# Re-weighting how the row-max score tiles are spread over the attention steps of a turn

A Trainium2 kernel in raw Bass, reviewed for correctness before it was run.

## The reference

~~~python
import numpy as np
import jax
import jax.numpy as jnp
def _softmax(x, axis=-1):
    return jax.nn.softmax(x, axis=axis)
def _gelu(x):
    return jax.nn.gelu(x, approximate=True)
def _silu(x):
    return jax.nn.silu(x)
def _sigmoid(x):
    return jax.nn.sigmoid(x)
def _layernorm(x, axis=-1, eps=1e-05):
    m = jnp.mean(x, axis=axis, keepdims=True)
    v = jnp.var(x, axis=axis, keepdims=True)
    return (x - m) / jnp.sqrt(v + eps)
def _scatter_add(tgt, idx, src, axis=0):
    return tgt.at[idx].add(src)
def _segment_sum(src, seg, n):
    return jax.ops.segment_sum(src, seg, n)
kernel_name = 'mk_macaron_d1_jaxref_r4_e17090'
def setup_inputs(seed: int=0):
    np.random.seed(seed)
    _w = jnp.asarray
    def _L0_attn_setup():
        import jax, jax.numpy as jnp
        import numpy as np
        H = 16
        def _alibi_slopes(n):
            start = 2.0 ** (-2.0 ** (-(np.log2(n) - 3)))
            return np.array([start * start ** i for i in range(n)], dtype=np.float32)
        key = jax.random.key(seed)
        ks = jax.random.split(key, 6)
        B, L, C = (2, 512, 256)
        scale = 0.02
        return {'q': jax.random.normal(ks[0], (B, L, C), dtype=jnp.float32), 'Wq': jax.random.normal(ks[1], (C, C), dtype=jnp.float32) * scale, 'Wk': jax.random.normal(ks[2], (C, C), dtype=jnp.float32) * scale, 'Wv': jax.random.normal(ks[3], (C, C), dtype=jnp.float32) * scale, 'Wo': jax.random.normal(ks[4], (C, C), dtype=jnp.float32) * scale, 'bo': jax.random.normal(ks[5], (C,), dtype=jnp.float32) * scale}
    _L0_attn_in = _L0_attn_setup()
    def _L0_ffn_setup():
        import jax, jax.numpy as jnp
        import numpy as np
        DIM = 256
        HIDDEN = 768
        SCALE = 1.0 / 127.0
        def _dequant(w_int, dtype):
            return w_int.astype(dtype) * jnp.asarray(SCALE, dtype)
        key = jax.random.key(seed)
        k_x, k_g, k_u, k_d = jax.random.split(key, 4)
        x = jax.random.normal(k_x, (4, 512, DIM), dtype=jnp.float32)
        w_gate = jax.random.randint(k_g, (HIDDEN, DIM), -127, 128, dtype=jnp.int32)
        w_up = jax.random.randint(k_u, (HIDDEN, DIM), -127, 128, dtype=jnp.int32)
        w_down = jax.random.randint(k_d, (DIM, HIDDEN), -127, 128, dtype=jnp.int32)
        return {'x': x, 'w_gate': w_gate, 'w_up': w_up, 'w_down': w_down}
    _L0_ffn_in = _L0_ffn_setup()
    _d = {'L0_attn_q': _L0_attn_in['q'], 'L0_attn_Wq': _L0_attn_in['Wq'], 'L0_attn_Wk': _L0_attn_in['Wk'], 'L0_attn_Wv': _L0_attn_in['Wv'], 'L0_attn_Wo': _L0_attn_in['Wo'], 'L0_attn_bo': _L0_attn_in['bo'], 'L0_ffn_w_gate': _L0_ffn_in['w_gate'], 'L0_ffn_w_up': _L0_ffn_in['w_up'], 'L0_ffn_w_down': _L0_ffn_in['w_down']}
    _x0 = _d['L0_attn_q']
    _d['L0_attn_q'] = jax.random.normal(jax.random.fold_in(jax.random.key(seed), 1), (8, 512, 256), dtype=_x0.dtype)
    del _x0
    return _d
def reference(L0_attn_q, L0_attn_Wq, L0_attn_Wk, L0_attn_Wv, L0_attn_Wo, L0_attn_bo, L0_ffn_w_gate, L0_ffn_w_up, L0_ffn_w_down):
    def _L0_attn_ref(q, Wq, Wk, Wv, Wo, bo):
        import jax, jax.numpy as jnp
        import numpy as np
        H = 16
        def _alibi_slopes(n):
            start = 2.0 ** (-2.0 ** (-(np.log2(n) - 3)))
            return np.array([start * start ** i for i in range(n)], dtype=np.float32)
        B, L, C = q.shape
        D = C // H
        inv_sqrt_d = jnp.asarray(D, q.dtype) ** (-0.5)
        def proj(x, W):
            return (x @ W.T).reshape(B, L, H, D).transpose(0, 2, 1, 3)
        qh, kh, vh = (proj(q, Wq), proj(q, Wk), proj(q, Wv))
        pos = jnp.arange(L)
        rel = jnp.abs(pos[None, :] - pos[:, None]).astype(q.dtype)
        slopes = jnp.asarray(_alibi_slopes(H), dtype=q.dtype)
        bias = (-slopes)[:, None, None] * rel
        scores = jnp.einsum('bhld,bhsd->bhls', qh, kh) * inv_sqrt_d + bias[None]
        attn = jax.nn.softmax(scores, axis=-1)
        out = jnp.einsum('bhls,bhsd->bhld', attn, vh)
        out = out.transpose(0, 2, 1, 3).reshape(B, L, C)
        return out @ Wo.T + bo
    def _L0_ffn_ref(x, w_gate, w_up, w_down):
        import jax, jax.numpy as jnp
        import numpy as np
        DIM = 256
        HIDDEN = 768
        SCALE = 1.0 / 127.0
        def _dequant(w_int, dtype):
            return w_int.astype(dtype) * jnp.asarray(SCALE, dtype)
        wg = _dequant(w_gate, x.dtype)
        wu = _dequant(w_up, x.dtype)
        wd = _dequant(w_down, x.dtype)
        gate = jnp.einsum('bsd,hd->bsh', x, wg)
        up = jnp.einsum('bsd,hd->bsh', x, wu)
        h = jax.nn.silu(gate) * up
        return jnp.einsum('bsh,dh->bsd', h, wd)
    x = L0_attn_q
    x = x + 0.5 * _L0_ffn_ref(_layernorm(x, axis=-1), L0_ffn_w_gate, L0_ffn_w_up, L0_ffn_w_down)
    x = x + _L0_attn_ref(_layernorm(x, axis=-1), L0_attn_Wq, L0_attn_Wk, L0_attn_Wv, L0_attn_Wo, L0_attn_bo)
    x = x + 0.5 * _L0_ffn_ref(_layernorm(x, axis=-1), L0_ffn_w_gate, L0_ffn_w_up, L0_ffn_w_down)
    return x
_drawn_inputs = setup_inputs
def setup_inputs(seed=0):
    import zlib
    import numpy as np
    out = dict(_drawn_inputs(seed))
    spreads = {}
    factors = {'L0_attn_Wq': 35.652,
     'L0_attn_Wk': 35.332,
     'L0_attn_Wv': 34.73,
     'L0_attn_Wo': 34.803,
     'L0_attn_bo': 64.0}
    for name, (base, spread) in spreads.items():
        noise = np.random.default_rng([zlib.crc32(name.encode()), seed]).standard_normal(out[name].shape)
        drawn = base * np.exp(spread * noise) if base else spread * noise
        out[name] = jnp.asarray(drawn.astype(out[name].dtype))
    for name, factor in factors.items():
        out[name] = (out[name] * factor).astype(out[name].dtype)
    return out
~~~

## The kernel before

This version passed the check below.

Parts that the change does not touch are left out, as marked.

~~~python
from contextlib import ExitStack
import numpy as np
import concourse.bass as bass
from concourse import mybir
F32 = mybir.dt.float32
F32R = mybir.dt.float32r
I32 = mybir.dt.int32
ALU = mybir.AluOpType
ACT = mybir.ActivationFunctionType
P = 128
B, L, C = 8, 512, 256
H, D = 16, 16
FF = 768
TT = L // P
KC = C // P
FT = FF // P
QH = 4
NQ = H // QH
STEPS = 2 * TT
SEG = 64
NSEG = L // SEG
ROW_BIAS = 4 * D
ROW_MAX = ROW_BIAS + 4 * NSEG
ROWS = ROW_MAX + 2
PUTS = 16 * 4
DEQ = float(np.float32(1.0 / 127.0))
EXACT = 4096.0
EPS = 1e-5
MAGIC = float(0x5F3759DF)
NEWTON = 3
LINKS = 3 + 3 * NEWTON
LN_OPS = TT + TT + LINKS
def slopes():
    start = 2.0 ** (-2.0 ** (-(np.log2(H) - 3)))
    return np.array([start * start ** i for i in range(H)], dtype=np.float32)
def hi_lo(a):
    a = np.asarray(a, np.float32)
    u = a.view(np.uint32)
    hi = ((u + 0x7FF + ((u >> 12) & 1)) & np.uint32(0xFFFFF000)).view(np.float32)
    return hi, a - hi
def tables():
    s = slopes()
    pos = np.arange(L, dtype=np.float64)
    centre = SEG * np.arange(NSEG) + (SEG - 1) / 2
    inside = (np.arange(L)[None, :] // SEG) == np.arange(NSEG)[:, None]
    one = inside.astype(np.float32)
    off = np.where(inside, pos[None, :] - centre[:, None], 0.0).astype(np.float32)
    qb = np.zeros((4 * NSEG, H, L), np.float32)
    for h in range(H):
        a_hi, a_lo = hi_lo(one * s[h])
        b_hi, b_lo = hi_lo(off * s[h])
        qb[:, h] = np.concatenate([a_hi, a_lo, b_hi, b_lo])
    dist = (-np.abs(pos[None, :] - centre[:, None])).astype(np.float32)
    sign = np.sign(pos[None, :] - centre[:, None]).astype(np.float32)
    kb = np.concatenate([dist, dist, sign, sign, np.ones((2, L), np.float32)])
    j, i = np.arange(P)[:, None], np.arange(P)[None, :]
    t = SEG * (i // SEG) + (SEG - 1) / 2
    over = (i // SEG == j // SEG) & ((i > t) == (j > t)) & (np.abs(i - t) > np.abs(j - t))
    excess = np.where(over, 2.0 * np.abs(i - j), 0.0)
    diag = np.exp(-s.astype(np.float64)[None, :, None] * excess[:, None, :]).astype(np.float32)
    return {"q_bias": qb, "k_bias": kb, "diag_table": diag, "eye_table": np.eye(P, dtype=np.float32)}
FILLS = {
    (0, 3): "heads3_prev", (0, 5): "max1", (0, 6): "xt0_next", (0, 7): "xt1_next",
    (1, 1): "turn1_prev", (1, 2): "qk0_next", (1, 3): "qk1_next", (1, 5): "heads0", (1, 6): "max2",
    (1, 7): "qk2_next",
    (2, 1): "qk3_next", (2, 2): "v0_next", (2, 3): "heads1", (2, 5): "max3", (2, 6): "v1_next",
    (2, 7): "out0_prev",
    (3, 1): "out1_prev", (3, 3): "heads2", (3, 5): "max0_next", (3, 7): "turn0",
}
ALL_FILLS = list(FILLS.values())
FILLS_BEFORE = ["qk0_next", "qk1_next", "qk2_next", "qk3_next", "v0_next", "v1_next", "max0_next"]
FIRST_FILLS = [f for f in ALL_FILLS if not f.endswith("_prev")]
LAST_FILLS = [f for f in ALL_FILLS if not f.endswith("_next") or f.startswith("xt")]
TAIL_FILLS = ["heads3_prev", "turn1_prev", "out0_prev", "out1_prev"]
WEIGHT_SCORES, WEIGHT_VALUES = 2, 4.4
WEIGHTS = {"heads": 2, "max": 2, "turn": 2, "xt": 2, "qk": 6, "v": 6, "out": 6}
MAX_TILES = 2 * NQ * STEPS
MAX_LEAD = 28
def pieces(n, s):
    if s % 2 == 0:
        return ("scores", "half0", "half1")
    if (n, s - 1) in FILLS:
        return ("scores", "values", "half0", "half1")
    return ("scores", "half0", "half1", "values")
def spread_tiles():
    def weight(n, s, piece):
        if piece.startswith("half"):
            return WEIGHTS[FILLS[n, s].split("_")[0][:-1]] / 2 if (n, s) in FILLS else 0
        return WEIGHT_SCORES if piece == "scores" else WEIGHT_VALUES
    steps = [(n, s) for n in range(NQ) for s in range(STEPS)]
    whole = sum(weight(n, s, piece) for n, s in steps for piece in pieces(n, s))
    done, made, out = 0.0, 0, {}
    for n, s in steps:
        out[n, s] = []
        for piece in pieces(n, s):
            done += weight(n, s, piece)
            until = int(MAX_TILES * done / whole + 1e-6)
            out[n, s].append(until - made)
            made = until
    assert made == MAX_TILES
    return out
TILES_AT = spread_tiles()
SPLIT, HEADS, OUT = ("xt", "qk", "turn"), ("heads",), ("out",)
STAGED = SPLIT + HEADS + OUT
def count_before(b, name, kinds):
    def of(fills):
        return len([f for f in fills if f.startswith(kinds)])
    def at(fills):
        return of(fills[:fills.index(name)])
    if isinstance(b, int):
        if b < 0:
            return at(FILLS_BEFORE)
        if b == 0:
            return of(FILLS_BEFORE) + at(FIRST_FILLS)
        if b >= B - 1:
            until = of(FILLS_BEFORE) + of(FIRST_FILLS) + (B - 2) * of(ALL_FILLS)
            return until + (at(LAST_FILLS) if b == B - 1 else of(LAST_FILLS) + at(TAIL_FILLS))
    return b * of(ALL_FILLS) + (of(FILLS_BEFORE) + of(FIRST_FILLS) - of(ALL_FILLS) + at(ALL_FILLS))
def fill_no(b, name):
    return count_before(b, name, ("",))
def slot_of(b, name):
    assert len([f for f in ALL_FILLS if f.startswith(STAGED)]) % 2 == 0
    return count_before(b if isinstance(b, int) else 1, name, STAGED) % 2
def two_before(b, name):
    def of(fills):
        return [f for f in fills if f.startswith(STAGED)]
    if isinstance(b, int) and b < 0:
        fills, earlier = of(FILLS_BEFORE), []
    elif isinstance(b, int) and b == 0:
        fills, earlier = of(FIRST_FILLS), of(FILLS_BEFORE)
    elif isinstance(b, int) and b == B - 1:
        fills, earlier = of(LAST_FILLS), of(ALL_FILLS)
    elif isinstance(b, int) and b >= B:
        fills, earlier = TAIL_FILLS, of(LAST_FILLS)
    else:
        fills, earlier = of(ALL_FILLS), of(ALL_FILLS)
        assert of(FIRST_FILLS)[-2:] == earlier[-2:]
    i = fills.index(name)
    if i >= 2:
        return b, fills[i - 2]
    return (b - 1, earlier[i - 2]) if earlier else None
def build_program(nc, d_x, d_wgu, d_wdn, d_watt, d_bo, d_qb, d_kb, d_diag, d_eye, d_out):
    d_parts = nc.dram_tensor("parts_scratch", (NQ, 2, QH * D, 4, L), F32).ap()
    with ExitStack() as ctx:
        def sem(name):
            return ctx.enter_context(nc.semaphore(name))
        cursor = [-(-nc.sbuf_base // 32) * 32]
        def sb(name, shape, dt=F32, at=None):
            size = 4 * int(np.prod(shape[1:]))
            offset = cursor[0] if at is None else at
            if at is None:
                cursor[0] += -(-size // 32) * 32
            assert offset + size <= nc.sbuf_usable_end
            return nc.alloc_sbuf_tensor_at(name, shape, dt, offset=offset)
        def here():
            return cursor[0]
        x_sb = sb("x_sb", [P, B * TT * C])
        wgu_r = sb("wgu_r", [P, KC, 2 * FF], F32R, at=here())
        wgu = sb("wgu", [P, KC, 2 * FF])
        wdn_r = sb("wdn_r", [P, FT, C], F32R, at=here())
        wdn = sb("wdn", [P, FT, C])
        wqkv = sb("wqkv", [P, 2, KC, 3 * C], F32R)
        wo = sb("wo", [P, 2, KC, C], F32R)
        bo = sb("bo", [P, C])
        eye = sb("eye", [P, P])
        diag = sb("diag", [P, H, P])
        q_aug = sb("q_aug", [P, H, L], F32R)
        wgu_i = sb("wgu_i", [P, KC, 2 * FF], I32, at=here())
        wdn_i = sb("wdn_i", [P, FT, C], I32, at=here() + 4 * KC * 2 * FF)
        k_aug = sb("k_aug", [P, H, L], F32R)
        v_aug = sb("v_aug", [P, TT, H, 2 * D])
        xn = sb("xn", [P, TT, C])
        xnt = sb("xnt", [P, 2, KC, L], F32R)
        row_max = sb("row_max", [P, 2, TT, QH])
        max_in = sb("max_in", [P, TT, 2 * QH])
        den = sb("den", [P, 2, TT, QH, 1])
        stats = sb("stats", [P, TT, 6])
        mean_var = sb("mean_var", [P, TT, 2])
        var = sb("var", [P, TT])
        rstd = sb("rstd", [P, TT])
        newton = sb("newton", [P, TT])
        w_max = sb("w_max", [P, 3])
        w_top = sb("w_top", [P, 1])
        beyond = sb("beyond", [P, 1], I32)
        own = here()
        hid = sb("hid", [P, 2, L])
        hid_r = sb("hid_r", [P, 2, FT, L], F32R)
        gated = sb("gated", [P, 2, L])
        w_att = sb("w_att", [P, KC, 4 * C])
        cursor[0] = own
        probs = sb("probs", [P, 2, QH, L])
        parts = sb("parts", [P, 2, 2, 2, L], F32R)
        v_new = sb("v_new", [P, TT, C])
        heads_t = sb("heads_t", [P, L])
        heads = sb("heads", [P, TT, C])
        att_t = sb("att_t", [P, 2, KC, L], F32R)
        max_row = sb("max_row", [2 * QH, L], F32R)
        stage = sb("stage", [P, 2, L])
        ps = ctx.enter_context(nc.psum_tensor("ps", [P, 8, L], F32))
        scores_at, max_at, pv, misc = 0, 4, ps[:, 6, :], ps[:, 7, :]
        gate_at, up_at, turn_at, y_at = 0, 2, 4, 6
        misc_tiles = misc.rearrange("p (t c) -> p t c", t=2)
        x_in = [sem(f"x_loaded{b}") for b in range(B)]
        gu_in, dn_in, eye_in, watt_in, att_in, aug_in, stored = (
            sem(n) for n in ("gu_in", "dn_in", "eye_in", "watt_in", "att_in", "aug_in", "stored"))
        w_ready, w_seen, w_reduced, beyond_ready = (sem(n) for n in ("w_ready", "w_seen", "w_reduced", "beyond_ready"))
        watt_hi, watt_ready, w_general = sem("watt_hi"), sem("watt_ready"), sem("w_general")
        ln_step, xn_ready = sem("ln_step"), sem("xn_ready")
        ffn = [{n: sem(f"{n}_{w}") for n in ("turned", "xnt_ready", "gate_done", "up_done", "gated_ready",
                                             "hid_ready", "hid_hi", "hid_lo", "xnt_hi", "y_done", "y_used")} for w in ("a", "c")]
        ones_set, bo_added = sem("ones_set"), sem("bo_added")
        filled, drained = sem("filled"), sem("drained")
        split_hi = sem("split_hi")
        done = {kinds: sem(f"{kinds[0]}_done") for kinds in (SPLIT, HEADS, OUT)}
        def wait_done(eng, b, name):
            kinds = next(k for k in done if name.startswith(k))
            eng.wait_ge(done[kinds], count_before(b, name, kinds) + 1)
        s1_done, s1_used = sem("s1_done"), sem("s1_used")
        neg_hi, neg_ready = sem("neg_hi"), sem("neg_ready")
        aug_done = [sem(f"aug_done{n}") for n in range(NQ)]
        parts_out = sem("parts_out")
        max_moved = sem("max_moved")
        st_done, exp_done, fixed = sem("st_done"), sem("exp_done"), sem("fixed")
        pv_done, heads_t_ready, den_ready, v_ready = (sem(n) for n in ("pv_done", "heads_t_ready", "den_ready", "v_ready"))
        block = ctx.enter_context(nc.Block())
        def wait(eng, s, value):
            if not (isinstance(value, int) and value <= 0):
                eng.wait_ge(s, value)
        def turns(eng, body):
            body(0)
            with eng.Fori(1, B - 1) as b:
                body(b)
            body(B - 1)
        def first(b):
            return isinstance(b, int) and b == 0
        def last(b):
            return isinstance(b, int) and b == B - 1
        def fills_of(b):
            return FIRST_FILLS if first(b) else LAST_FILLS if last(b) else ALL_FILLS
        def x_of(b, tile, n=1):
            at = b * (TT * C) + tile * C
            return x_sb[:, bass.ds(at, n * C)]
        def fill_parts(b, name):
            base = name.split("_")[0]
            seq = b + 1 if name.endswith("_next") else b - 1 if name.endswith("_prev") else b
            return seq, base[:-1], int(base[-1])
        def hi_and_lo(name):
            base = name.split("_")[0]
            kind, part = base[:-1], int(base[-1])
            if kind == "qk":
                return parts[:, part // 2, part % 2, 0, :], parts[:, part // 2, part % 2, 1, :]
            to = xnt if kind == "xt" else att_t
            return to[:, 0, part, :], to[:, 1, part, :]
        @block.sync
        def _(sp):
            sp.dma_start(x_sb[:, 0:TT * C], d_x[0]).then_inc(x_in[0], 16)
            sp.dma_start(wgu_i[:], d_wgu.rearrange("(k p) n -> p k n", p=P)).then_inc(gu_in, 16)
            sp.dma_start(eye[:], d_eye).then_inc(eye_in, 16)
            sp.dma_start(wdn_i[:], d_wdn.rearrange("(k p) n -> p k n", p=P)).then_inc(dn_in, 16)
            for b in range(1, B):
                sp.dma_start(x_sb[:, b * TT * C:(b + 1) * TT * C], d_x[b]).then_inc(x_in[b], 16)
                if b == 1:
                    sp.dma_start(w_att[:], d_watt.rearrange("(k p) n -> p k n", p=P)).then_inc(watt_in, 16)
            sp.dma_start(bo[:], d_bo.to_broadcast([P, C])).then_inc(att_in, 16)
            sp.dma_start(diag[:], d_diag).then_inc(att_in, 16)
            def put_parts(quad):
                these = slice((quad % 2) * QH * D, (quad % 2 + 1) * QH * D)
                for is_k in range(2):
                    for twice in range(2):
                        rows = slice(twice, 4, 2) if is_k else slice(2 * twice, 2 * twice + 2)
                        sp.dma_start(d_parts[quad, is_k, :, rows, :], parts[these, quad // 2, is_k, :, :].bitcast(F32)
                                     ).then_inc(parts_out, 16)
            def get_rows(quad, count):
                sp.wait_ge(parts_out, PUTS * count)
                for is_k, aug in ((0, q_aug), (1, k_aug)):
                    sp.dma_start(aug[0:ROW_BIAS, quad * QH:(quad + 1) * QH, :].bitcast(F32),
                                 d_parts[quad, is_k].rearrange("(h d) r t -> (d r) h t", h=QH)
                                 ).then_inc(aug_done[quad], 16)
            for quad in range(NQ):
                wait_done(sp, -1, f"qk{2 * (quad // 2) + 1}_next")
                put_parts(quad)
                get_rows(quad, quad + 1)
            def turn(b):
                for n in range(NQ):
                    if not last(b):
                        if n == 0:
                            wait_done(sp, b, "qk1_next")
                            put_parts(0)
                        elif n == 1:
# ... lines 290 to 294 left out
                        sp.wait_ge(st_done, b * (NQ * STEPS) + (n + 1) * STEPS)
                        get_rows(n, NQ * (b + 1) + (n + 1 if n < 2 else NQ))
            turns(sp, turn)
            def store(b):
# ... lines 299 to 304 left out
        def _(pool):
# ... lines 306 to 323 left out
            def place_v(b, quad):
# ... lines 325 to 327 left out
                ).then_inc(v_ready, 1)
            def split(b, name):
                hi, lo = hi_and_lo(name)
                pool.wait_ge(split_hi, count_before(b, name, SPLIT) + 1)
# ... lines 332 to 339 left out
            def take(b, name):
                if name.startswith(SPLIT):
                    split(b, name)
                elif name.startswith("out"):
                    add_out(b, name)
# ... lines 345 to 355 left out
            def turn(b):
                for n in range(NQ):
                    for s in range(STEPS):
# ... lines 359 to 373 left out
                        if not last(b):
# ... lines 375 to 379 left out
                            if (n, s) == (3, 4):
                                place_v(b + 1, 2)
                        name = FILLS.get((n, s))
                        if name in fills_of(b):
                            take(b, name)
# ... lines 385 to 389 left out
        def _(act):
# ... lines 391 to 419 left out
            def drain(b, name):
# ... lines 421 to 423 left out
                if kind in STAGED:
# ... lines 425 to 427 left out
                    nc.scalar.activation(stage[:, slot_of(b, name), :], misc, ACT.Copy,
                                         scale=D ** -0.5 if kind == "qk" and part % 2 == 0 else 1.0
                                         ).then_inc(drained, 1)
                    if kind in SPLIT:
# ... lines 432 to 452 left out
            def turn(b):
                for n in range(NQ):
                    for s in range(STEPS):
# ... lines 456 to 463 left out
                        nc.scalar.activation(probs[:, kt % 2, 2 * pair:2 * pair + 2, :], ps[:, at:at + 2, :],
                                             ACT.Exp).then_inc(exp_done, 1)
                        name = FILLS.get((n, s))
                        if name in fills_of(b):
                            drain(b, name)
# ... lines 469 to 474 left out
        def _(dve):
# ... lines 476 to 480 left out
            def ln_links(no, which):
                for link in which:
# ... lines 483 to 494 left out
                    elif link % 3 == 1:
                        ins = nc.vector.tensor_tensor(newton[:, :], newton[:, :], var[:, :], ALU.mult)
                    else:
                        ins = nc.vector.scalar_tensor_tensor(rstd[:, :], newton[:, :], 1.5, rstd[:, :],
                                                             ALU.add, ALU.mult)
# ... lines 500 to 517 left out
            def ffn_turn(w, b):
                s = ffn[w]
                then = (2 * w * B + b + 1, b + 1) if not last(b) else (B, 0) if w == 0 else None
                for f in range(FT):
                    dve.wait_ge(s["gated_ready"], FT * b + f + 1)
# ... lines 523 to 607 left out
            def turn(b):
                then = (2 * B, 0) if last(b) else (B + b + 1, b + 1)
                made = 0
                for n in range(NQ):
                    for s in range(STEPS):
# ... lines 613 to 639 left out
                        elif (n, s) == (0, 5):
                            ln_apply(*then, (3,))
                        name = FILLS.get((n, s))
                        if name in fills_of(b) and name.startswith(HEADS):
                            divide(b, name)
# ... lines 645 to 649 left out
        def _(pe):
            def matmul(out, lhs, rhs, start, stop, **k):
                return nc.tensor.matmul(out, lhs, rhs, start=start, stop=stop, **k)
            def turn_x(w, b):
                s = ffn[w]
                pe.wait_ge(xn_ready, TT * (2 * w * B + b + 1))
                if w == 1:
                    wait(pe, s["xnt_ready"], 2 * b - 2)
                else:
                    wait(pe, s["xnt_ready"], 2 * b)
                for k in range(KC):
# ... lines 661 to 664 left out
            def ffn_turn(w, b):
                s = ffn[w]
                if w == 0:
                    pe.wait_ge(s["xnt_ready"], 2 * b + 2)
                else:
                    wait(pe, s["xnt_ready"], 2 * b)
                either(lambda weights, r: gate_up(weights[0], r, s, b))
# ... lines 672 to 681 left out
            def gate_up(weights, dtype, s, b):
                for f in range(FT):
                    wait(pe, s["hid_ready"], FT * b + f - 1)
                    for which, at, done in ((0, gate_at, "gate_done"), (1, up_at, "up_done")):
                        w0 = which * FF + f * P
                        for k in range(KC):
                            for part in range(2):
                                moving = xnt[:, part, k, :]
                                ins = matmul(ps[:, at + f % 2, :], weights[:, k, w0:w0 + P],
                                             moving if dtype == F32R else moving.bitcast(F32),
                                             k == 0 and part == 0, k == KC - 1 and part == 1)
                        ins.then_inc(s[done], 1)
            def down(weights, dtype, s, b):
                for f in range(FT):
                    for part in range(2):
                        pe.wait_ge(s["hid_lo" if part else "hid_hi"], FT * b + f + 1)
                        for t in range(TT):
                            out = ps[:, y_at + t // 2, (t % 2) * C:(t % 2 + 1) * C]
                            tokens = hid_r[:, part, f, t * P:(t + 1) * P]
                            ins = matmul(out, tokens if dtype == F32R else tokens.bitcast(F32), weights[:, f, :],
                                         f == 0 and part == 0 and t % 2 == 0, f == FT - 1 and part == 1,
                                         skip_group_check=True)
# ... lines 704 to 717 left out
            def fill(b, name, halves=(0, 1)):
# ... lines 719 to 747 left out
                elif kind == "turn":
                    if halves[0] == 0:
                        wait_done(pe, b, "heads1" if part == 0 else "heads3_prev")
                    for t in tiles:
                        ins = nc.tensor.transpose(misc[:, t * P:(t + 1) * P], heads[:, t, part * P:(part + 1) * P], eye[:])
# ... lines 753 to 792 left out
            def turn(b):
                made = 0
                for n in range(NQ):
                    for s in range(STEPS):
# ... lines 797 to 806 left out
                        ins.then_inc(st_done, 1)
                        name = FILLS.get((n, s))
                        for piece, count in zip(pieces(n, s), TILES_AT[n, s]):
                            if piece == "values" and s > 1:
                                weigh_values(quad_no, n, (s - 3) // 2, b)
                            elif piece == "values" and not (first(b) and n == 0):
                                weigh_values(quad_no - 1, (n - 1) % NQ, TT - 1, b)
                            elif piece.startswith("half") and name in fills_of(b):
                                fill(b, name, (int(piece[-1]),))
                            scores_for_max(b, made, made + count)
                            made += count
# ... lines 818 to 823 left out
def kernel(**inputs):
# ... lines 825 to 839 left out
    args = [nc.dram_tensor(n, a.shape, mybir.dt.from_np(a.dtype), kind="ExternalInput").ap() for n, a in arrays.items()]
    args.append(nc.dram_tensor("x_out", (B, P, TT * C), F32, kind="ExternalOutput").ap())
# ... lines 842 to 845 left out
~~~

## The change

Each turn but the last makes 64 score tiles for the row maxima, and `spread_tiles` deals them out over the 32 attention steps in proportion to the work of each piece. During the first six steps of quad 0 VectorE is also running the layer norm of the next sequence, so it falls behind on the max reductions. `LN_SHARE = 0.5` halves the weight of those steps, so that fewer max tiles land there and the rest move to later steps. The total stays at `MAX_TILES`, and PE and VectorE read the same `TILES_AT` table.

~~~diff
--- before.py
+++ after.py
@@ -72,8 +72,9 @@
 FIRST_FILLS = [f for f in ALL_FILLS if not f.endswith("_prev")]
 LAST_FILLS = [f for f in ALL_FILLS if not f.endswith("_next") or f.startswith("xt")]
 TAIL_FILLS = ["heads3_prev", "turn1_prev", "out0_prev", "out1_prev"]
 WEIGHT_SCORES, WEIGHT_VALUES = 2, 4.4
+LN_SHARE = 0.5
 WEIGHTS = {"heads": 2, "max": 2, "turn": 2, "xt": 2, "qk": 6, "v": 6, "out": 6}
 MAX_TILES = 2 * NQ * STEPS
 MAX_LEAD = 28
 def pieces(n, s):
@@ -83,11 +84,12 @@
         return ("scores", "values", "half0", "half1")
     return ("scores", "half0", "half1", "values")
 def spread_tiles():
     def weight(n, s, piece):
+        share = LN_SHARE if n == 0 and s < 6 else 1
         if piece.startswith("half"):
-            return WEIGHTS[FILLS[n, s].split("_")[0][:-1]] / 2 if (n, s) in FILLS else 0
-        return WEIGHT_SCORES if piece == "scores" else WEIGHT_VALUES
+            return WEIGHTS[FILLS[n, s].split("_")[0][:-1]] / 2 * share if (n, s) in FILLS else 0
+        return (WEIGHT_SCORES if piece == "scores" else WEIGHT_VALUES) * share
     steps = [(n, s) for n in range(NQ) for s in range(STEPS)]
     whole = sum(weight(n, s, piece) for n, s in steps for piece in pieces(n, s))
     done, made, out = 0.0, 0, {}
     for n, s in steps:
~~~

## The check

The check is the build for the chip, then a run in the instruction-level simulator with its race detector on. The run must end, and the outputs must be finite and agree with the reference within bounds. The ways it can end:

A. it passes
B. a data race: two accesses to the same memory (SBUF, PSUM or DRAM) that nothing orders, a PSUM bank conflict among them
C. a semaphore race: a wait that different increments can meet, or an increment or clear that is not ordered with a wait and can change what the wait sees
D. deadlock or hang: instructions wait on each other for ever, whether the build finds the cycle, the simulator stops, or the run times out
E. NaN or inf turns up in an output or on the way
F. wrong values: finite, but they differ from the reference by more than the check allows
G. a read of memory that was never written or still holds another tile's data, or an access out of bounds
H. the build refuses the kernel: no space, an operand or instruction that the hardware rules do not allow, or a check of the builder such as low-precision accumulation
I. the chip stops the program with an error

## The review, before the run

Only `TILES_AT` changes. Buffers, operands, dtypes and shapes stay as they were. The risk lies in the order of instructions on PE and in who waits for which tile.

**Totals.** The old total weight is 64 (scores) + 70.4 (values) + 72 (fills) = 206.4. Quad 0 steps 0 to 5 weigh 8.4 + 2 + 8.4 + 2 + 8.4 = 29.2, so the new total is 191.8. The last piece still reaches 64, and `assert made == MAX_TILES` holds. `made` is monotone, so no count is negative.

**Agreement of engines.** The PE zips `pieces` with `TILES_AT`, and the DVE turn also starts at `made = 0`. Both derive from one table, and a turn but the last still makes 64 tiles. The `s1_done`/`s1_used` totals per trip are therefore unchanged, including inside `Fori`.

**Tiles against the max fills.** A quad needs 4 heads × 4 query tiles = 16 max tiles. `MAX_LEAD = 28` reads as the number of tiles made before a turn starts: all of quad 0 and 12 of quad 1. Fill `max1` transposes the finished maxima of quad 1, so 32 tiles must exist and at least 4 must be made in the turn first. Likewise `max2` needs 20, `max3` needs 36 and `max0_next` needs 52. In PE's `turn`, a half's `fill` is issued before that piece's own `scores_for_max`, so only the tiles of earlier pieces count.

| fill | step | needed | made before | made after |
|---|---|---|---|---|
| max1 | (0,5) | 4 | 22.8·64/206.4 → 7 | 11.4·64/191.8 = 3.80 → 3 |
| max2 | (1,6) | 20 | 26 | 23 |
| max3 | (2,5) | 36 | 41 | 39 |
| max0_next | (3,5) | 52 | 58 | 58 |

`max1` is one tile short. Step (0,4) has no fill, so the pieces of (0,5) are `("scores", "half0", "half1", "values")`. After half0 the sum is 11.9, or 3.97, which is still 3. The fourth tile (12.4, or 4.14) is dealt to half1 and issued only after half1's fill. Both halves of `max1` therefore precede tile 31, the last tile of quad 1.

PE would then wait for the negated maxima of quad 1 (`neg_ready`). The engine making those waits for the DVE's sixteenth reduction, and the DVE waits on `s1_done` for a tile queued behind PE's own wait. PE issues in order, so nothing breaks the cycle. It happens in the first turn, b = 0, because `FIRST_FILLS` holds `max1`.

**What would overturn this.** The bodies of `scores_for_max` and the max branch of `fill` are left out. If the lead counted differently (36 tiles ahead, say), `max1` would have slack. With 28, the old slacks were 3, 6, 5 and 6 tiles, which looks like a just-in-time choice.

**Found safe.**
- `q_aug`/`k_aug` reloads wait on `st_done` of the quad's last step. Max tiles of that quad come earlier in PE order, and moving tiles later within these bounds keeps that.
- Tiles of the next sequence begin at index 36, now later than before, so their rows have more time to arrive.
- The PSUM banks at `max_at` are still handed over by `s1_done`/`s1_used`, which go by tile number.
- `slot_of`, `count_before` and the staged fills do not read `TILES_AT`.
- The arithmetic of each tile is unchanged, so values cannot drift.

**Least trusted place:** fill `max1` at (0,5), where three tiles precede a wait that needs four.

Chances: A 0.18, B 0.02, C 0.01, D 0.75, E 0.01, F 0.02, G 0.005, H 0.005, I 0.00.

Forecast: D

## The result

The version deadlocked.

~~~text
DeadlockException: Deadlock detected!
simulate(): machine quiescent with 59 timeline(s) still parked — deadlock:
  core 0 I-1024: parked on SemWait { wait: SyncWait { sync_type: semaphore, id: 148, ant_name: Some("filled"), wait_mode: sem_ge_imm, wait_value: Some(8), wait_reg: None }, receive_overhead_ns: 4 }
  core 0 I-139: parked on SemWait { wait: SyncWait { sync_type: semaphore, id: 151, ant_name: Some("xt_done"), wait_mode: sem_ge_imm, wait_value: Some(8), wait_reg: None }, receive_overhead_ns: 0 }
  core 0 I-2406: parked on SemWait { wait: SyncWait { sync_type: semaphore, id: 154, ant_name: Some("s1_done"), wait_mode: sem_ge_imm, wait_value: Some(32), wait_reg: None }, receive_overhead_ns: 7 }
  core 0 I-2408: parked on DeviceAcquire { device: Engine { engine: DVE, component: WAIT_STAGE }, role: OTHER, parts: DeviceParts { mask: 65535, mode: 0 } }
  core 0 I-2410: parked on DeviceAcquire { device: Engine { engine: DVE, component: WAIT_STAGE }, role: OTHER, parts: DeviceParts { mask: 65535, mode: 0 } }
  core 0 I-2412: parked on DeviceAcquire { device: Engine { engine: DVE, component: WAIT_STAGE }, role: OTHER, parts: DeviceParts { mask: 65535, mode: 0 } }
  core 0 I-2414: parked on DeviceAcquire { device: Engine { engine: DVE, component: WAIT_STAGE }, role: OTHER, parts: DeviceParts { mask: 65535, mode: 0 } }
  core 0 I-2416: parked on DeviceAcquire { device: Engine { engine: DVE, component: WAIT_STAGE }, role: OTHER, parts: DeviceParts { mask: 65535, mode: 0 } }
  core 0 I-2418: parked on DeviceAcquire { device: Engine { engine: DVE, component: WAIT_STAGE }, role: OTHER, parts: DeviceParts { mask: 65535, mode: 0 } }
  core 0 I-2420: parked on DeviceAcquire { device: Engine { engine: DVE, component: WAIT_STAGE }, role: OTHER, parts: DeviceParts { mask: 65535, mode: 0 } }
  core 0 I-2422: parked on DeviceAcquire { device: Engine { engine: DVE, component: WAIT_STAGE }, role: OTHER, parts: DeviceParts { mask: 65535, mode: 0 } }
  core 0 I-2430: parked on DeviceAcquire { device: Engine { engine: DVE, component: ISSUE_QUEUE }, role: OTHER, parts: DeviceParts { mask: 65535, mode: 0 } }
  core 0 I-363: parked on SemWait { wait: SyncWait { sync_type: semaphore, id: 165, ant_name: Some("exp_done"), wait_mode: sem_ge_imm, wait_value: Some(7), wait_reg: None }, receive_overhead_ns: 35 }
  core 0 I-365: parked on DeviceAcquire { device: Engine { engine: Pool, component: WAIT_STAGE }, role: OTHER, parts: DeviceParts { mask: 65535, mode: 0 } }
  core 0 I-367: parked on DeviceAcquire { device:
~~~

## The repair

A later version passed the same check. Against the failing version:

~~~diff
--- before.py
+++ after.py
@@ -67,19 +67,19 @@
     (2, 7): "out0_prev",
     (3, 1): "out1_prev", (3, 3): "heads2", (3, 5): "max0_next", (3, 7): "turn0",
 }
 ALL_FILLS = list(FILLS.values())
 FILLS_BEFORE = ["qk0_next", "qk1_next", "qk2_next", "qk3_next", "v0_next", "v1_next", "max0_next"]
 FIRST_FILLS = [f for f in ALL_FILLS if not f.endswith("_prev")]
 LAST_FILLS = [f for f in ALL_FILLS if not f.endswith("_next") or f.startswith("xt")]
 TAIL_FILLS = ["heads3_prev", "turn1_prev", "out0_prev", "out1_prev"]
 WEIGHT_SCORES, WEIGHT_VALUES = 2, 4.4
-LN_SHARE = 0.5
+LN_SHARE = 0.7
 WEIGHTS = {"heads": 2, "max": 2, "turn": 2, "xt": 2, "qk": 6, "v": 6, "out": 6}
 MAX_TILES = 2 * NQ * STEPS
 MAX_LEAD = 28
 def pieces(n, s):
     if s % 2 == 0:
         return ("scores", "half0", "half1")
     if (n, s - 1) in FILLS:
         return ("scores", "values", "half0", "half1")
     return ("scores", "half0", "half1", "values")
~~~

## Why

`spread_tiles` decides how many row-max score tiles PE issues after each piece of a step. The added line `share = LN_SHARE if n == 0 and s < 6 else 1`, with `LN_SHARE = 0.5`, moves tiles from quad 0's steps 0 to 5 to later ones. One of those steps, (0, 5), holds the fill `max1`, and the move leaves too few tiles ahead of it.

**Arithmetic.** The weights sum to 206.4 before the change. The six steps weigh 29.2, so the new sum is 191.8. The weight dealt before `half0` of (0, 5) falls from 22.8 to 11.4. That is 22.8 × 64 / 206.4 = 7.07, so 7 tiles before the change, and 11.4 × 64 / 191.8 = 3.80, so 3 tiles after it. With `MAX_LEAD = 28` tiles made before the turn, PE has issued 31 tiles when it reaches the fill. Quads 0 and 1 need 32.

**Order on PE.** (0, 4) has no fill, so the pieces of (0, 5) are `("scores", "half0", "half1", "values")`. For each piece the loop calls `fill(b, name, (int(piece[-1]),))` before `scores_for_max(b, made, made + count)`. After `half0` the count is still 3 (11.9 gives 3.97). After `half1` it is 4 (12.4 gives 4.14). The 32nd tile therefore stands behind both halves of `max1`.

**The cycle.** The message shows I-2406 waiting for `s1_done` at least 32. It names no engine for it, but the next ids listed, from I-2408 on, are parked on the DVE's wait stage, so the waiter is taken to be the DVE. The 32nd tile comes after `max1` in PE's order. PE's fill of `max1` in turn needs the maxima of quad 1, which the DVE completes only with that tile.

**The other parked waits fit.** `FILLS_BEFORE` holds 7 fills and `max1` is first in `FIRST_FILLS`, so `filled` at least 8 fits the drain of `max1` in the first turn. The drain follows the exponential of (0, 5) on ACT. At one `exp_done` per step the seventh belongs to (0, 6), behind that drain, hence the wait for 7. `xt_done` at least 8 is SP's `wait_done(sp, b, "qk1_next")`: four splits before the turn, then `xt0`, `xt1`, `qk0`, `qk1`. These are consequences, not causes.

**Repair.** The only changed line is `LN_SHARE = 0.7`. The sum becomes 197.64, and 15.96 × 64 / 197.64 = 5.17 gives 5 tiles before `half0`. PE has then issued 33 tiles, one more than needed. By the same formula, 4 tiles ahead of `half0` need a share of at least about 0.53 (not run). The other max fills still have enough tiles: `max2` has 24 against 20 needed, and `max3` has 40 against 36.

This removes the cycle itself, not just the report. No line shown guards it, however: `assert made == MAX_TILES` checks only the total. An assertion in `spread_tiles` that each max fill finds its quad's tiles already dealt would reject such a table at import (not run).

**Not settled.** The printed list breaks off before any line that can be identified as PE's. The max branch of `fill` and the body of `scores_for_max` are left out. That `MAX_LEAD` counts the tiles made before the turn, that PE waits on `neg_ready`, and which engine raises it, are inferred from names and from the counts.

## On a chip

By this reading it would hang on a chip too: the cycle is made of real semaphore waits, and the Trainium skill's page "PSUM — Partial Sum Buffer" says matmuls start and complete in program order, so the 32nd tile cannot overtake the fill. The skill's page "Debugging Trainium Hangs" lists an unsatisfiable set of semaphore waits as a cause of kernel hangs. No chip run is shown.

## The review in hindsight

The review was right, and the deciding step was the table of tiles needed against tiles made before each max fill. It did not stop at the unchanged total, which `assert made == MAX_TILES` already guarantees. It checked the count at the exact point of use: "`max1` is one tile short."

The second deciding step was to read the order inside the piece loop. The fourth tile, dealt to `half1`, is issued only after both halves of `max1`, so it does not help. Had the tile been credited to the whole step (0, 5), the shortage would have vanished on paper.

It also stated its main assumption, that `MAX_LEAD = 28` counts tiles made before the turn, and what would overturn it. The tool's `s1_done` wait of 32 fits 28 + 3 tiles issued, and `filled` at 8 fits `max1` in the first turn, as forecast. The wait inside the max fill remains an inference, since that branch is left out. No real flaw appears in the steps that carry the forecast.

## What to carry to other kernels

When a change only redistributes work along an in-order engine's queue, an unchanged total does not show that the run still ends. For each consumer in that queue, count the producers issued strictly ahead of it and compare with what it waits for. Include the order within one step, because an item dealt to the same piece may be issued after the wait. A tuning constant that can move an item past its consumer deserves an assertion on the prefix counts, not only on the sum.
